# Two attention layers around a routed top-2 expert mixture with gated updates

A Trainium2 kernel in raw Bass, and a series of changes to it. Each change is traced through the code, then its result is given.

The kernel runs in stages, each an `nc.Block()` with one program per engine: `setup`, attention layer 0, `experts`, `middle` and attention layer 1. Attention splits the queries, keys and row maxima into three bf16 parts, stacks them by DMA into three rotating buffers of `qs` and `ks`, and takes a maximum pass and an exponential pass over PSUM ring slots. `experts` streams 72 slot tiles through a software pipeline with eight `xg` buffers and two slots for most intermediates, and scatters the weighted rows to `v.mixed`. `middle` adds the two expert rows of each token, applies the gates and a layer norm, and clears the stack buffers `v.qs[:, 1:3]` and `v.ks[:, 1]` for layer 1. Within a stage, counting semaphores order every hand-over between engines.

## The inputs

The reference program's inputs, by name, type and shape:

~~~text
L0_attn_x: float32 [16, 256, 128]
L0_attn_w_qkv: float32 [128, 384]
L0_attn_b_qkv: float32 [384]
L0_attn_w_out: float32 [128, 128]
L0_attn_b_out: float32 [128]
L0_attn_w1_rpe: float32 [1, 32]
L0_attn_b1_rpe: float32 [32]
L0_attn_w2_rpe: float32 [32, 16]
L0_attn_b2_rpe: float32 [16]
L0_ffn_router_weight: float32 [8, 128]
L0_ffn_router_bias: float32 [8]
L0_ffn_gate_up_proj: float32 [8, 128, 512]
L0_ffn_gate_up_bias: float32 [8, 512]
L0_ffn_down_proj: float32 [8, 256, 128]
L0_ffn_down_bias: float32 [8, 128]
L1_attn_qk_w: float32 [128, 256]
L1_attn_qk_b: float32 [256]
L1_attn_v_w: float32 [128, 128]
L1_attn_cproj_w: float32 [128, 128]
L1_attn_resid_gain: float32 [1, 16, 1, 1]
L1_attn_skip_gain: float32 [1, 16, 1, 1]
L1_attn_centre_gain: float32 [1, 16, 1, 1]
L1_ffn_W: float32 [128, 128]
L1_ffn_b: float32 [128]
L1_ffn_V_r: float32 [128, 32]
L1_ffn_C: float32 [128, 32]
~~~

## The kernel

This version passes the check below. Parts that the changes do not touch are left out, as marked.

~~~python
from contextlib import ExitStack
import concourse.bass as bass
from concourse import mybir
ALU = mybir.AluOpType
ACT = mybir.ActivationFunctionType
F32 = mybir.dt.float32
BF16 = mybir.dt.bfloat16
U32 = mybir.dt.uint32
I32 = mybir.dt.int32
AX = mybir.AxisListType
P = 128
B, T, D = 16, 256, 128
H, HD = 16, 8
Q4 = 4
NT = B * T // P
E, I = 8, 256
TOPK = 2
G = 8
SLOT_TILES = NT * TOPK + E
FLIGHT = 8
SPARE = FLIGHT * P
RPE = 32
RANK = 32
ALPHA, LIMIT = 1.702, 7.0
EPS = 1e-5
QSCALE = float(HD) ** -0.5
NEG = -1.0e30
PARTS = 3
PAIRS = 6
QROWS = PAIRS * HD
REL = 512
TAB = 384
C_EYE, C_MA, C_MB = 0, P, 2 * P
C_UT = 3 * P
C_RANK = C_UT + T + P
C_FLIP = C_RANK + E
C_BEFORE = C_FLIP + 128
C_TILES = C_BEFORE + 128
C_ROWS = C_TILES + NT + SLOT_TILES
C_SPARE = C_ROWS + NT
C_ALL = C_SPARE + FLIGHT
W_LOADS, R_LOADS = 20, 5
PAIR_OF_ONES = float.fromhex("0x1.007f00p+0")
class Step:
    def __init__(self, k, J=0, period=3, count=B):
        self.k, self.J, self.period, self.count = k, J, period, count
    def n(self, d=0):
        return self.k + d + self.period * self.J
    def turn(self, d=0):
        return (self.k + d) // self.period + self.J
    def has(self, d=0):
        return 0 <= self.k + d < self.count
    def buf(self, d=0):
        return (self.k + d) % self.period
class Shared:
    pass
def build(nc, x_in, w_qkv, b_qkv, w_out, b_out, w1_rpe, b1_rpe, w2_rpe, b2_rpe, router_w, router_b,
          gu_w, gu_b, down_w, down_b, qk_w, qk_b, v_w, cproj_w, resid, skip, centre, f_w, f_b, f_v, f_c,
          consts, rel, out):
    with ExitStack() as ctx:
        def sb(name, shape, dt=F32):
            return ctx.enter_context(nc.sbuf_tensor(name, shape, dt))
        def sem(name):
            return ctx.enter_context(nc.semaphore(name))
# ... lines 65 to 71 left out
        v.ps = ctx.enter_context(nc.psum_tensor("ps", [P, 8, 512], F32))
# ... lines 73 to 126 left out
        v.bias_f = nc.dram_tensor("bias_f", (H, REL), F32, kind="Internal")
        v.bias_r = nc.dram_tensor("bias_r", (H, REL), BF16, kind="Internal")
        v.parts_d = nc.dram_tensor("parts_d", (3, 2, PARTS, P, T), BF16, kind="Internal")
        v.bias3_d = nc.dram_tensor("bias3_d", (PARTS, 5 * E, P), BF16, kind="Internal")
        v.slots_in = nc.dram_tensor("slots_in", (SLOT_TILES * P, D + 2), F32, kind="Internal")
        v.mixed = nc.dram_tensor("mixed", (SPARE + TOPK * B * T, D), F32, kind="Internal")
        v.max_d = nc.dram_tensor("max_d", (3, PARTS, 2, H, P), BF16, kind="Internal")
# ... lines 134 to 138 left out
def setup(nc, v):
# ... lines 140 to 165 left out
    NB = H * TAB // 512
# ... lines 167 to 188 left out
    with nc.Block() as block:
# ... lines 190 to 246 left out
        def _(sp):
# ... lines 248 to 287 left out
            for i, src in enumerate((v.bias_r, v.bias_f)):
                sp.dma_start((v.tabA, v.tabB)[i][:], bass.AP(src, 1, [[1, P], [REL, H], [1, TAB]])).then_inc(tab_ld[i], 16)
            sp.wait_ge(eb_parts, 5)
            sp.dma_start(v.bias3_d[:].rearrange("c r n -> r c n"), b3[:]).then_inc(eb_load, 16)
            sp.wait_ge(eb_load, 48)
            sp.wait_ge(zero_tile, 1)
            sp.dma_start(v.slots_in[:, :].rearrange("(t p) d -> p t d", p=P),
                         zero.unsqueeze(1).broadcast_to([P, SLOT_TILES, D + 2])).then_inc(cleared, 16)
            sp.wait_ge(cleared, 16)
        @block.gpsimd
        def _(pool):
            nc.gpsimd.memset(v.zrow[:], 0.0).then_inc(zeroed, 1)
            for buf in range(3):
                nc.gpsimd.memset(v.qs[:, buf].bitcast(F32), 0.0).then_inc(zeroed, 1)
                nc.gpsimd.memset(v.ks[:, buf].bitcast(F32), 0.0).then_inc(zeroed, 1)
            nc.gpsimd.memset(v.vpad[:], 0.0).then_inc(zeroed, 1)
            nc.gpsimd.memset(v.onespad[:], 0.0).then_inc(zeroed, 1)
            pool.wait_ge(zeroed, 9)
            for i in range(4):
                nc.gpsimd.memset(v.onespad[:, i, 8 * i:8 * i + 8], 1.0).then_inc(zeroed, 1)
            pool.wait_ge(zeroed, 13)
            nc.gpsimd.memset(v.ks[32:64].rearrange("p b h t -> p (b h t)").bitcast(F32), PAIR_OF_ONES).then_inc(zeroed, 1)
        @block.vector
        def _(dve):
# ... lines 312 to 315 left out
            dve.wait_ge(r_load, 16 * R_LOADS)
            nc.vector.tensor_scalar(hid[0:RPE, :], relb, rpc[:, 0:1], rpc[:, 1:2], ALU.mult, ALU.add).then_inc(hidden, 1)
            dve.wait_ge(hidden, 1)
            nc.vector.tensor_scalar(hid[0:RPE, :], hid[0:RPE, :], 0.0, None, ALU.max).then_inc(hidden, 1)
# ... lines 320 to 344 left out
            nc.vector.tensor_tensor(v.wvs[:].rearrange("p (h d) -> p h d", d=HD), vw,
                                    gains[:, 1, :].unsqueeze(2).broadcast_to([P, H, HD]), ALU.mult).then_inc(copied, 1)
            nc.vector.scalar_tensor_tensor(v.wv1[:, 1, :].rearrange("p (h d) -> p h d", d=HD), vw, -1.0,
                                           gains[:, 2, :].unsqueeze(2).broadcast_to([P, H, HD]),
                                           ALU.mult, ALU.mult).then_inc(copied, 1)
            dve.wait_ge(eb_load, 32)
            for c in range(PARTS):
                nc.vector.tensor_copy(b3[:, c, :], b40[:]).then_inc(eb_parts, 1)
                if c < PARTS - 1:
                    dve.wait_ge(eb_parts, 2 * c + 1)
                    nc.vector.tensor_tensor(b40[:], b40[:], b3[:, c, :], ALU.subtract).then_inc(eb_parts, 1)
                    dve.wait_ge(eb_parts, 2 * c + 2)
            dve.wait_ge(small_mm, 1)
            nc.vector.tensor_copy(v.rwT[:], ps[:, 2, 8:8 + E]).then_inc(small_cp, 1)
            nc.vector.tensor_scalar(v.cols[:, 0:1], ps[:, 2, 0:1], QSCALE, None, ALU.mult).then_inc(small_cp, 1)
            nc.vector.tensor_copy(v.cols[:, 1:3], ps[:, 2, 1:3]).then_inc(small_cp, 1)
            nc.vector.tensor_scalar(v.cols[:, 3:4], ps[:, 2, 3:4], QSCALE, None, ALU.mult).then_inc(small_cp, 1)
            nc.vector.tensor_copy(v.cols[:, 4:6], ps[:, 2, 4:6]).then_inc(small_cp, 1)
            nc.vector.tensor_copy(fvT, ps[0:RANK, 2, 128:256]).then_inc(small_cp, 1)
            nc.vector.tensor_copy(fcT, ps[0:RANK, 2, 256:384]).then_inc(small_cp, 1)
            dve.wait_ge(small_cp, 7)
            nc.vector.tensor_copy(bvb, v.cols[:, 2:3].broadcast_to([P, P])).then_inc(small_cp, 1)
            dve.wait_ge(small_mm, 2)
            nc.vector.tensor_copy(v.bo[:], ps[:, 3, 0:P]).then_inc(small_cp, 1)
            nc.vector.tensor_copy(v.feff[:], ps[:, 3, P:2 * P]).then_inc(small_cp, 1)
            nc.vector.memset(ones128, 1.0).then_inc(small_cp, 1)
            routing(dve)
        @block.scalar
        def _(act):
            layernorm_scalar(nc, act, v, ln, sq, rs)
            for g in range(G):
                act.wait_ge(tr, g + 1)
                nc.scalar.activation(xnT[:, 512 * g:512 * g + 512], ps[:, 4 + g % 2, :], ACT.Copy).then_inc(trc, 1)
            for k in range(2 * NB):
                act.wait_ge(tab_mm, k + 1)
                n = k % NB
                nc.scalar.activation(tabs[k // NB][:, 512 * n:512 * n + 512], ps[:, 4 + k % 3, :], ACT.Copy).then_inc(tab_cp, 1)
                if k == 2 * NB - 8:
                    act.wait_ge(gaps, 2)
                    ew, gap = rt[:, 6], small[:, 3 * NT:4 * NT]
                    nc.scalar.activation(ew, ew, ACT.Exp).then_inc(ex, 1)
                    nc.scalar.activation(gap, gap, ACT.Exp).then_inc(ex, 1)
        @block.tensor
        def _(pe):
# ... lines 389 to 405 left out
            nc.tensor.matmul(ps[0:RANK, 2, 256:384], fc, eye, start=True, stop=True).then_inc(small_mm, 1)
            pe.wait_ge(small_cp, 1)
            for g in range(G):
                pe.wait_ge(trc, g + 1)
# ... lines 410 to 415 left out
                mm.then_inc(lg, 1)
            pe.wait_ge(small_cp, 8)
            nc.tensor.matmul(ps[:, 3, 0:P], bvb, v.wo0[:], start=True, stop=False)
            nc.tensor.matmul(ps[:, 3, 0:P], v.ones[0:1, 0:P], bor, start=False, stop=True)
# ... lines 420 to 434 left out
def layernorm_ready(g):
    return 7 if g < G // 2 else 13
def layernorm_vector(nc, dve, v, ln, sq, rs, x_load=None):
    for half in range(2):
# ... lines 439 to 442 left out
        if x_load is not None:
            dve.wait_ge(x_load, 16 * (half + 1))
        nc.vector.tensor_reduce(s, xh, AX.X, ALU.add).then_inc(ln, 1)
        dve.wait_ge(ln, n + 1)
        nc.vector.tensor_scalar(m, s, 1.0 / D, None, ALU.mult).then_inc(ln, 1)
        dve.wait_ge(ln, n + 2)
        nc.vector.tensor_tensor(gh, xh, m.unsqueeze(2).broadcast_to([P, 16, D]), ALU.subtract).then_inc(ln, 1)
        dve.wait_ge(sq, half + 1)
        nc.vector.tensor_reduce(var, v.squares, AX.X, ALU.add).then_inc(ln, 1)
        dve.wait_ge(rs, half + 1)
        nc.vector.reciprocal(r, r).then_inc(ln, 1)
        dve.wait_ge(ln, n + 5)
        nc.vector.tensor_tensor(gh, gh, r.unsqueeze(2).broadcast_to([P, 16, D]), ALU.mult).then_inc(ln, 1)
def layernorm_scalar(nc, act, v, ln, sq, rs):
    for half in range(2):
# ... lines 458 to 461 left out
        nc.scalar.activation(v.stat[:, 2, a], v.stat[:, 1, a], ACT.Sqrt, bias=v.eps[:, 0:1], scale=1.0 / D).then_inc(rs, 1)
def pipeline(eng, body, first, loop, rounds, last, period, count):
    for k in range(first, loop):
        body(Step(k, 0, period, count))
    with eng.Fori(0, rounds) as J:
        for r in range(period):
            body(Step(loop + r, J, period, count))
    for k in range(loop + period * rounds, last + 1):
        body(Step(k, 0, period, count))
def experts(nc, v):
# ... lines 472 to 494 left out
    a_done = sem("ex_a_done")
    a_full, a_evac = sem("ex_a_full"), sem("ex_a_evac")
    dn_full, y_evac = sem("ex_dn_full"), sem("ex_y_evac")
    def run(eng, body):
        pipeline(eng, body, -1, 7, 8, SLOT_TILES + 3, FLIGHT, SLOT_TILES)
    with nc.Block() as block:
        @block.sync
        def _(sp):
            def body(s):
                if s.has(1):
                    b = s.buf(1)
                    if s.has(-7):
                        turn = 16 * (s.turn(-7) + 1)
                        sp.wait_ge(y_store[b], turn if isinstance(turn, int) else sp.snap(sp.to_reg(turn)))
                    sp.dma_start(xg[:, b, :], v.slots_in[bass.ds(s.n(1) * P, P), :]).then_inc(x_load[b], 16)
            run(sp, body)
        @block.tensor
        def _(pe):
            def expert(s, d):
                return nc.tensor.value_load(v.owner[0:1, bass.ds(s.n(d), 1)], min_val=0, max_val=E - 1)
            def body(s):
                if s.has(1):
                    b = s.buf(1)
                    pe.wait_ge(x_load[b], 16 * (s.turn(1) + 1))
                    if s.has(-1):
                        pe.wait_ge(x_evac, s.n(-1) + 1)
                    nc.tensor.transpose(ps[:, 2 + b % 2, 0:P], xg[:, b, 0:D], eye).then_inc(x_full, 1)
                if s.has(-2):
                    b = s.buf(-2) % 2
                    pe.wait_ge(a_done, s.n(-2) + 1)
                    if s.has(-4):
                        pe.wait_ge(a_evac, s.n(-4) + 1)
                    for c in range(2):
                        mm = nc.tensor.transpose(ps[:, 4 + b, P * c:P * c + P], ac[:, b, P * c:P * c + P], eye)
                    mm.then_inc(a_full, 1)
                if s.has():
                    b = s.buf() % 2
                    e = expert(s, 0)
                    if s.k == 0:
                        pe.wait_ge(ones_set, 1)
                    pe.wait_ge(x_evac, s.n() + 1)
                    if s.has(-2):
                        pe.wait_ge(clipped, 2 * (s.n(-2) + 1))
                    nc.tensor.matmul(ps[:, b, :], xgT[:, b, :], wgu[:, bass.ds(e, 1), :].rearrange("p a n -> p (a n)"),
                                     start=True, stop=False)
                    nc.tensor.matmul(ps[:, b, :], onesb, gub[:, bass.ds(e, 1), :].rearrange("p a n -> p (a n)"),
                                     start=False, stop=True).then_inc(gu_full, 1)
                if s.has(-3):
                    b = s.buf(-3) % 2
                    e = expert(s, -3)
                    pe.wait_ge(a_evac, s.n(-3) + 1)
                    if s.has(-5):
                        pe.wait_ge(y_evac, 2 * (s.n(-5) + 1))
                    o = ps[:, 6 + b, 0:D]
                    for c in range(2):
                        nc.tensor.matmul(o, acT[:, b, P * c:P * c + P],
                                         wdn[:, bass.ds(e, 1), c, :].rearrange("p a n -> p (a n)"), start=(c == 0), stop=False)
                    nc.tensor.matmul(o, onesb, dnb[:, bass.ds(e, 1), :].rearrange("p a n -> p (a n)"),
                                     start=False, stop=True).then_inc(dn_full, 1)
            run(pe, body)
        @block.scalar
        def _(act):
            def body(s):
                if s.has(1):
                    b = s.buf(1) % 2
                    act.wait_ge(x_full, s.n(1) + 1)
                    if s.has(-1):
                        act.wait_ge(gu_full, s.n(-1) + 1)
                    nc.scalar.activation(xgT[:, b, :], ps[:, 2 + b, 0:P], ACT.Copy).then_inc(x_evac, 1)
                if s.has(-2):
                    b = s.buf(-2) % 2
                    act.wait_ge(a_full, s.n(-2) + 1)
                    if s.has(-4):
                        act.wait_ge(dn_full, s.n(-4) + 1)
                    nc.scalar.activation(acT[:, b, :], ps[:, 4 + b, 0:I], ACT.Copy).then_inc(a_evac, 1)
                if s.has():
                    b = s.buf() % 2
                    act.wait_ge(clipped, 2 * s.n() + 1)
                    if s.has(-2):
                        act.wait_ge(glu, s.n(-2) + 1)
                    nc.scalar.activation(sg[:, b, :], gt[:, b, :], ACT.Sigmoid, scale=ALPHA).then_inc(sig, 1)
            run(act, body)
        @block.vector
        def _(dve):
            nc.vector.memset(onesb, 1.0).then_inc(ones_set, 1)
            def body(s):
                if s.has():
                    b = s.buf() % 2
                    dve.wait_ge(gu_full, s.n() + 1)
                    if s.has(-2):
                        dve.wait_ge(glu, s.n(-2) + 1)
                        dve.wait_ge(a_done, s.n(-2) + 1)
                    nc.vector.tensor_scalar(gt[:, b, :], ps[:, b, 0:I], LIMIT, None, ALU.min).then_inc(clipped, 1)
                    nc.vector.tensor_scalar(up[:, b, :], ps[:, b, I:2 * I], LIMIT, -LIMIT, ALU.min, ALU.max
                                            ).then_inc(clipped, 1)
                if s.has(-1):
                    b = s.buf(-1) % 2
                    dve.wait_ge(glu, s.n(-1) + 1)
                    dve.wait_ge(clipped, 2 * (s.n(-1) + 1))
                    if s.has(-3):
                        dve.wait_ge(a_full, s.n(-3) + 1)
                    nc.vector.scalar_tensor_tensor(ac[:, b, :], up[:, b, :], 1.0, gl[:, b, :], ALU.add, ALU.mult
                                                   ).then_inc(a_done, 1)
                if s.has(-3):
                    dve.wait_ge(dn_full, s.n(-3) + 1)
                    if s.has(-7):
                        dve.wait_ge(y_store[s.buf(-7)], 16 * (s.turn(-7) + 1))
                    b = s.buf(-3)
                    nc.vector.tensor_tensor(rows[:, b:b + 1], xg[:, b, D:D + 1], cst[:, C_SPARE + b:C_SPARE + b + 1], ALU.max
                                            ).then_inc(y_evac, 1)
                    nc.vector.tensor_scalar(yo[:, b % 4, :], ps[:, 6 + b % 2, 0:D], xg[:, b, D + 1:D + 2], None, ALU.mult
                                            ).then_inc(y_evac, 1)
            run(dve, body)
        @block.gpsimd
        def _(pool):
            def body(s):
                if s.has(-4):
                    pool.wait_ge(y_evac, 2 * (s.n(-4) + 1))
                if s.has():
                    b = s.buf() % 2
                    pool.wait_ge(sig, s.n() + 1)
                    if s.has(-2):
                        pool.wait_ge(a_done, s.n(-2) + 1)
                    nc.gpsimd.tensor_tensor(gl[:, b, :], gt[:, b, :], sg[:, b, :], ALU.mult).then_inc(glu, 1)
                if s.has(-4):
                    b = s.buf(-4)
                    nc.gpsimd.indirect_dma_start(v.mixed[:, :], bass.IndirectOffsetOnAxis(ap=rows[:, b:b + 1], axis=0),
                                                 yo[:, b % 4, :], None).then_inc(y_store[b], 16)
            run(pool, body)
            for b in range(FLIGHT):
                pool.wait_ge(y_store[b], 16 * (SLOT_TILES // FLIGHT))
def middle(nc, v):
    sem = v.sem
# ... lines 628 to 641 left out
    def tiles(a, g):
        return a[:, 4 * g:4 * g + 4, :]
    def four(a):
        return a.rearrange("p (t d) -> p t d", d=D)
    with nc.Block() as block:
        @block.sync
        def _(sp):
            for g in range(G):
                if g >= 4:
                    sp.wait_ge(res, 4 * (g - 4) + 1)
                for k in range(TOPK):
                    first = SPARE + B * T * k + 4 * P * g
                    sp.dma_start(four(ys[:, g % 4, k]),
                                 v.mixed[first:first + 4 * P, :].rearrange("(c p) d -> p c d", p=P)).then_inc(got[g % 4], 16)
        @block.gpsimd
        def _(pool):
            for g in range(G + 1):
                if g in (2, 3):
                    nc.gpsimd.memset(v.qs[:, g - 1].bitcast(F32), 0.0).then_inc(cleared, 1)
                if g == 4:
                    nc.gpsimd.memset(v.ks[:, 1].bitcast(F32), 0.0).then_inc(cleared, 1)
                if g < G:
                    y, z = ys[:, g % 4, 0], ys[:, g % 4, 1]
                    pool.wait_ge(got[g % 4], 32 * (g // 4 + 1))
                    nc.gpsimd.tensor_tensor(y, y, z, ALU.add).then_inc(mix, 1)
                    pool.wait_ge(mix, 2 * g + 1)
                    nc.gpsimd.tensor_tensor(four(z), four(y), tiles(gate, g), ALU.mult).then_inc(mix, 1)
                if g >= 1:
                    z = ys[:, (g - 1) % 4, 1]
                    pool.wait_ge(s1, g)
                    pool.wait_ge(mix, 2 * g)
                    nc.gpsimd.tensor_tensor(z, z, sgm[:, (g - 1) % 2], ALU.mult).then_inc(scaled, 1)
            pool.wait_ge(cleared, 3)
            pool.wait_ge(scaled, G)
            nc.gpsimd.memset(v.ks[32:64, 1].bitcast(F32), PAIR_OF_ONES).then_inc(cleared, 1)
        @block.vector
        def _(dve):
            nc.vector.memset(v.eps[:], EPS).then_inc(eps_set, 1)
            def residual(g):
                n = 4 * g
                dve.wait_ge(scaled, g + 1)
                nc.vector.tensor_tensor(tiles(x, g), tiles(x, g), four(ys[:, g % 4, 1]), ALU.add).then_inc(res, 1)
                dve.wait_ge(res, n + 1)
                nc.vector.tensor_reduce(stat[:, 0, 4 * g:4 * g + 4], tiles(x, g), AX.X, ALU.add).then_inc(res, 1)
                dve.wait_ge(res, n + 2)
                nc.vector.tensor_scalar(stat[:, 3, 4 * g:4 * g + 4], stat[:, 0, 4 * g:4 * g + 4], 1.0 / D, None, ALU.mult
                                        ).then_inc(res, 1)
                dve.wait_ge(res, n + 3)
                nc.vector.tensor_tensor(tiles(gate, g), tiles(x, g),
                                        stat[:, 3, 4 * g:4 * g + 4].unsqueeze(2).broadcast_to([P, 4, D]), ALU.subtract
                                        ).then_inc(res, 1)
            def variance(g):
                dve.wait_ge(sqd, g + 1)
                nc.vector.tensor_reduce(stat[:, 1, 4 * g:4 * g + 4], four(sqr[:, g % 2]), AX.X, ALU.add).then_inc(var, 1)
            def normalise(g):
                r = stat[:, 2, 4 * g:4 * g + 4]
                dve.wait_ge(sqt, g + 1)
                nc.vector.reciprocal(r, r).then_inc(nrm, 1)
                dve.wait_ge(nrm, 2 * g + 1)
                nc.vector.tensor_tensor(tiles(gate, g), tiles(gate, g), r.unsqueeze(2).broadcast_to([P, 4, D]), ALU.mult
                                        ).then_inc(nrm, 1)
            def silu(g):
                dve.wait_ge(s2, g + 1)
                nc.vector.tensor_tensor(tiles(gate, g), four(ps[:, 4 + g % 4, :]), tiles(gate, g), ALU.mult).then_inc(gd, 1)
            for g in range(G + 3):
                for stage, lag in ((residual, 0), (normalise, 2), (variance, 1), (silu, 3)):
                    if 0 <= g - lag < G:
                        stage(g - lag)
        @block.scalar
        def _(act):
            def mixture_sigmoid(g):
                act.wait_ge(mix, 2 * g + 1)
                if g >= 2:
                    act.wait_ge(scaled, g - 1)
                nc.scalar.activation(sgm[:, g % 2], ys[:, g % 4, 0], ACT.Sigmoid).then_inc(s1, 1)
            def square(g):
                act.wait_ge(res, 4 * g + 4)
                if g >= 2:
                    act.wait_ge(var, g - 1)
                nc.scalar.activation(four(sqr[:, g % 2]), tiles(gate, g), ACT.Square).then_inc(sqd, 1)
            def root(g):
                act.wait_ge(var, g + 1)
                nc.scalar.activation(stat[:, 2, 4 * g:4 * g + 4], stat[:, 1, 4 * g:4 * g + 4], ACT.Sqrt,
                                     bias=v.eps[:, 0:1], scale=1.0 / D).then_inc(sqt, 1)
            def transposed(g):
                act.wait_ge(tr, g + 1)
                nc.scalar.activation(xnT[:, 512 * g:512 * g + 512], ps[:, g % 4, :], ACT.Copy).then_inc(trc, 1)
            def ffn_sigmoid(g):
                act.wait_ge(fm, g + 1)
                nc.scalar.activation(tiles(gate, g), four(ps[:, 4 + g % 4, :]), ACT.Sigmoid).then_inc(s2, 1)
            act.wait_ge(eps_set, 1)
            for g in range(-1, G + 3):
                for stage, lag in ((mixture_sigmoid, -1), (ffn_sigmoid, 3), (square, 0), (root, 1), (transposed, 2)):
                    if 0 <= g - lag < G:
                        stage(g - lag)
        @block.tensor
        def _(pe):
            for g in range(G):
                pe.wait_ge(nrm, 2 * g + 2)
                if g >= 4:
                    pe.wait_ge(trc, g - 3)
                for c in range(4):
                    mm = nc.tensor.transpose(ps[:, g % 4, P * c:P * c + P], gate[:, 4 * g + c, :], eye)
                mm.then_inc(tr, 1)
                pe.wait_ge(trc, g + 1)
                if g >= 4:
                    pe.wait_ge(gd, g - 3)
                for c in range(4):
                    t = 4 * g + c
                    o = ps[:, 4 + g % 4, D * c:D * c + D]
                    nc.tensor.matmul(o, v.ones[0:1, 0:P], v.fb[:], start=(c == 0), stop=False, skip_group_check=True)
                    mm = nc.tensor.matmul(o, xnT[:, P * t:P * t + P], v.feff[:], start=False, stop=True,
                                          skip_group_check=True)
                mm.then_inc(fm, 1)
class Units:
# ... lines 757 to 762 left out
    def exists(self, k, kind):
        return 0 <= (k if kind == "A" else k - 1) < B
    def slot(self, k, pos):
        return (len(self.order) * k + pos) % 3
    def before(self, k, pos):
        n = len(self.order) * k + pos - 3
        while n >= 0:
# ... lines 770 to 775 left out
def attention(nc, v, layer):
    U = Units(8 if layer == 0 else 6)
    NU = U.count
# ... lines 779 to 787 left out
    def sem(name):
        return v.sem(f"l{layer}_{name}")
# ... lines 790 to 801 left out
    part_st = [sem(f"part_st{i}") for i in range(3)]
    stack_ld = [sem(f"stack_ld{i}") for i in range(3)]
    max_st = [sem(f"max_st{i}") for i in range(3)]
    max_ld = [sem(f"max_ld{i}") for i in range(3)]
    if layer == 0:
        sorted_in = sem("sorted_in")
        labelled = sem("labelled")
    else:
        e_full, e_evac = sem("e_full"), sem("e_evac")
        fin_done = sem("fin")
        out_st = [sem(f"out_st{i}") for i in range(3)]
    STACK_DMAS = 10
    LOOP = 3
    MISC = ["QK", "V", "E", "Y", "M"] if layer else ["QK", "V", "Y", "M"]
    LAG = {"QK": 1, "V": 0, "E": -2, "Y": -2, "M": 0}
    EVAC = {"QK": qk_evac, "V": v_evac, "Y": y_evac, "M": mt_evac}
    if layer:
        EVAC["E"] = e_evac
    COUNT = {"QK": 2, "V": 3 if layer else 2, "E": 1, "Y": 1, "M": 1}
    def misc_free(eng, s, use):
        at = MISC.index(use)
        for back in range(0, -3, -1):
            for m in reversed(MISC[:at] if back == 0 else MISC):
                if s.has(back + LAG[m]):
                    eng.wait_ge(EVAC[m], COUNT[m] * (s.n(back + LAG[m]) + 1))
                    return
    def heads_of(kind, j):
        if layer == 0:
            return range(4 * (j // 2), 4 * (j // 2) + 4), j % 2, T
        if j < 4:
            return range(4 * j, 4 * j + 4), (1 if kind == "A" else 0), T
        return range(8 * (j - 4), 8 * (j - 4) + 8), (0 if kind == "A" else 1), P
    def emit(eng, body):
        pipeline(eng, body, -1, LOOP, 4, B + 1, 3, B)
    with nc.Block() as block:
        @block.sync
        def _(sp):
            def ahead(*counts):
                return [c if isinstance(c, int) else sp.snap(sp.to_reg(c)) for c in counts]
            def stacks(s):
                b = s.buf(1)
                made, stored, scored = ahead(s.n(1) + 1, 16 * (s.turn(1) + 1), NU * (s.n(-2) + 1))
                sp.wait_ge(s3_done, made)
                sp.dma_start(v.parts_d[b].rearrange("a c p t -> p a c t"), qk3[:]).then_inc(part_st[b], 16)
                sp.wait_ge(part_st[b], stored)
                if s.has(-2):
                    sp.wait_ge(full["B"], scored)
                part = v.parts_d[b].rearrange("a c (d h) t -> a (c d) h t", d=HD)
                for row, n in ((0, 3), (3, 2), (5, 1)):
                    sp.dma_start(qs[8 * row:8 * (row + n), b], part[0, 0:8 * n]).then_inc(stack_ld[b], 16)
                for row, c in enumerate((0, 0, 0, 1, 1, 2)):
                    sp.dma_start(ks[8 * row:8 * row + 8, b], part[1, 8 * c:8 * c + 8]).then_inc(stack_ld[b], 16)
                sp.dma_start(qs[QROWS:QROWS + PARTS, b], v.zrow[:].unsqueeze(1).broadcast_to([PARTS, H, T])
                             ).then_inc(stack_ld[b], 16)
            def maxima(s):
# ... lines 857 to 862 left out
                for t in range(2):
                    sp.dma_start(qs[QROWS:QROWS + PARTS, b, :, P * t:P * t + P], v.max_d[b, :, t]
                                 ).then_inc(max_ld[b], 16)
            def body(s):
                if s.has(1):
                    stacks(s)
                if s.has():
                    maxima(s)
# ... lines 871 to 879 left out
            for b in range(3):
                uses = len(range(b, B, 3))
                sp.wait_ge(max_ld[b], 32 * uses)
                if layer:
                    sp.wait_ge(out_st[b], 16 * uses)
        def rest_one(eng, ops, s):
            eng.wait_ge(s1_done, s.n(1) + 1)
            ops.tensor_tensor(qkr[:], qkf[:], qk3[:, :, 0, :], ALU.subtract).then_inc(r1_done, 1)
        def rest_two(eng, ops, s):
            eng.wait_ge(s2_done, s.n(1) + 1)
            ops.tensor_tensor(qk3[:, :, 2, :], qkr[:], qk3[:, :, 1, :], ALU.subtract).then_inc(s3_done, 1)
        @block.gpsimd
        def _(pool):
            if layer == 0:
                for k in range(TOPK):
                    if k:
                        pool.wait_ge(sorted_in, 16 * NT)
                    nc.gpsimd.tensor_copy(v.rows[:, :, D:D + 1], v.rowid[:, k].unsqueeze(2)).then_inc(labelled, 1)
                    nc.gpsimd.tensor_copy(v.rows[:, :, D + 1:D + 2], v.wt[:, k].unsqueeze(2)).then_inc(labelled, 1)
                    pool.wait_ge(labelled, 2 * (k + 1))
                    for t in range(NT):
                        nc.gpsimd.indirect_dma_start(v.slots_in[:, :],
                                                     bass.IndirectOffsetOnAxis(ap=v.place[:, k, t:t + 1], axis=0),
                                                     v.rows[:, t, :], None).then_inc(sorted_in, 16)
                pool.wait_ge(sorted_in, 16 * TOPK * NT)
            def body(s):
                if s.has(1) and (layer or s.k >= LOOP):
                    rest_one(pool, nc.gpsimd, s)
                    rest_two(pool, nc.gpsimd, s)
            emit(pool, body)
        @block.vector
        def _(dve):
            def maximum(s, j, slot):
                heads, t, w = heads_of("A", j)
                dve.wait_ge(full["A"], NU * s.n() + j + 1)
                nc.vector.tensor_reduce(mx[:, s.buf(), t, heads[0]:heads[-1] + 1],
                                        ring[:, slot].rearrange("p (h n) -> p h n", n=w), AX.X, ALU.max
                                        ).then_inc(used["A"], 1)
            def add_bias(s, j, slot):
                heads, c, _ = heads_of("B", j)
                off = P * (1 - c)
                dve.wait_ge(full["B"], NU * s.n(-1) + j + 1)
                if s.has(-2):
                    dve.wait_ge(pv_done, NU * s.n(-2) + j + 1)
                nc.vector.tensor_tensor(probs[:, j, :].rearrange("p (h n) -> p h n", n=T),
                                        ring[:, slot].rearrange("p (h n) -> p h n", n=T),
                                        v.tabB[:, heads[0]:heads[0] + 4, off:off + T], ALU.add).then_inc(used["B"], 1)
            def divide(s):
                b = s.buf(-2)
# ... lines 929 to 933 left out
                if layer == 0:
                    nc.vector.tensor_tensor(on[:], od[:, 0:T], rden[:], ALU.mult).then_inc(on_done, 1)
                else:
                    nc.vector.scalar_tensor_tensor(on[:], od[:, 0:T], cols[:, 5:6], rden[:], ALU.mult, ALU.mult
                                                   ).then_inc(on_done, 1)
            def add_shape(s):
                b = s.buf(-2)
                dve.wait_ge(e_full, s.n(-2) + 1)
                dve.wait_ge(on_done, s.n(-2) + 1)
                nc.vector.tensor_tensor(on[:], misc[:, 0:T], on[:], ALU.add).then_inc(e_evac, 1)
            def maximum_parts(s):
                m = mx[:, s.buf()]
                n = 4 * s.n()
                dve.wait_ge(used["A"], NU * (s.n() + 1))
                if s.has(-1):
                    dve.wait_ge(mt_full, s.n(-1) + 1)
                nc.vector.tensor_scalar(m3[:, 0], m, -1.0, None, ALU.mult).then_inc(max_parts, 1)
                dve.wait_ge(max_parts, n + 1)
                nc.vector.scalar_tensor_tensor(mres[:], m, -1.0, m3[:, 0], ALU.mult, ALU.subtract).then_inc(max_parts, 1)
                dve.wait_ge(max_parts, n + 2)
                nc.vector.tensor_copy(m3[:, 1], mres[:]).then_inc(max_parts, 1)
                dve.wait_ge(max_parts, n + 3)
                nc.vector.tensor_tensor(m3[:, 2], mres[:], m3[:, 1], ALU.subtract).then_inc(max_parts, 1)
            def project(s):
                y = yt[:].rearrange("p (c d) -> p c d", c=2)
                o = misc[:, 0:T].rearrange("p (c d) -> p c d", c=2)
                dve.wait_ge(y_full, s.n(-2) + 1)
                g = gate[:, bass.ds(s.n(-2) * 2, 2), :]
                if layer == 0:
                    if s.k == 2:
                        dve.wait_ge(sorted_in, 16 * TOPK * NT)
                    nc.vector.tensor_tensor(g, o, v.bo[:].unsqueeze(1).broadcast_to([P, 2, D]), ALU.add).then_inc(y_evac, 1)
                else:
                    xt = x[:, bass.ds(s.n(-2) * 2, 2), :]
                    if s.has(-3):
                        dve.wait_ge(out_st[s.buf(-3)], 16 * (s.turn(-3) + 1))
                    nc.vector.tensor_tensor(y, o, g, ALU.mult).then_inc(y_evac, 1)
                    dve.wait_ge(y_evac, s.n(-2) + 1)
                    nc.vector.tensor_tensor(y, xt, y, ALU.add).then_inc(fin_done, 1)
            def body(s):
                if s.has(-2):
                    divide(s)
                for pos, (kind, j) in enumerate(U.order):
                    if U.exists(s.k, kind):
                        (maximum if kind == "A" else add_bias if layer == 0 else lambda *a: None)(s, j, U.slot(s.k, pos))
                    if kind == "A" and j == NU - 1 and s.has():
                        maximum_parts(s)
                    if layer and pos == 4 and s.has(-2):
                        add_shape(s)
                    if layer == 0 and s.has(1):
                        if pos == 1 and s.k < LOOP:
                            rest_one(dve, nc.vector, s)
                        if pos == 4 and s.k < LOOP:
                            rest_two(dve, nc.vector, s)
                    if pos == 7 and s.has(-2):
                        project(s)
                if layer == 0 and s.k == B:
                    dve.wait_ge(full["A"], NU * B)
                    nc.vector.memset(v.biases.bitcast(F32), 0.0).then_inc(v.b_zero, 1)
            emit(dve, body)
        @block.scalar
        def _(act):
            def parts_one(s):
                b = s.buf(1)
                act.wait_ge(qk_full, s.n(1) + 1)
# ... lines 999 to 1005 left out
                if s.has():
                    act.wait_ge(part_st[s.buf()], 16 * (s.turn() + 1))
                nc.scalar.activation(qk3[:, :, 0, :], qkf[:], ACT.Copy).then_inc(s1_done, 1)
            def parts_two(s):
# ... lines 1010 to 1027 left out
            def max_rows(s):
                b = s.buf()
                act.wait_ge(mt_full, s.n() + 1)
                if s.has(-1):
                    act.wait_ge(max_st[s.buf(-1)], 16 * (s.turn(-1) + 1))
                nc.scalar.activation(mT[:], misc[0:PARTS * 2 * H, 0:P // 2].bitcast(BF16), ACT.Copy).then_inc(mt_evac, 1)
            def exponential(s, j, slot):
# ... lines 1035 to 1042 left out
            def store(s):
                b = s.buf(-2)
                act.wait_ge(fin_done, s.n(-2) + 1)
                act.dma_start(v.out[bass.ds(s.n(-2), 1)].rearrange("b (c p) d -> p (b c) d", p=P),
                             yt[:].rearrange("p (c d) -> p c d", c=2)).then_inc(out_st[b], 16)
            def body(s):
                if s.has():
                    if s.has(-1):
                        act.wait_ge(v_full, s.n(-1) + 1)
                    nc.scalar.activation(xb[:], xnT[:, bass.ds(s.n() * T, T)], ACT.Copy).then_inc(xb_done, 1)
                for pos, (kind, j) in enumerate(U.order):
                    if kind == "B" and U.exists(s.k, kind):
                        exponential(s, j, U.slot(s.k, pos))
                    if pos == 1 and s.has(1):
                        parts_one(s)
                    if pos == 4 and s.has(1):
                        parts_two(s)
                    if pos == 4 and s.has():
                        values(s)
                if layer and s.has(-2):
                    store(s)
                if s.has():
                    max_rows(s)
            emit(act, body)
        @block.tensor
        def _(pe):
            def batch_tokens(s, d):
                return xnT[:, bass.ds(s.n(d) * T, T)]
            def slot_free(s, pos):
                former = U.before(s.k, pos)
                if former:
# ... lines 1074 to 1139 left out
            def body(s):
                if s.has(-2):
                    values(s, -2, NU - 2)
                    values(s, -2, NU - 1)
                for pos, (kind, j) in enumerate(U.order):
                    if pos == 1 and s.has(1):
                        misc_free(pe, s, "QK")
                        for a in range(2):
                            mm = nc.tensor.matmul(misc[:, T * a:T * a + T], wqk[:, a, :], batch_tokens(s, 1),
                                                  start=True, stop=True)
                        mm.then_inc(qk_full, 1)
                    if pos == 4 and s.has():
                        misc_free(pe, s, "V")
                        pe.wait_ge(xb_done, s.n() + 1)
                        n = P if layer == 0 else 2 * P
                        w = v.wv0[:] if layer == 0 else v.wv1[:].rearrange("p a n -> p (a n)")
                        for c in range(2):
                            mm = nc.tensor.matmul(misc[:, n * c:n * c + n], xb[:, P * c:P * c + P], w,
                                                  start=True, stop=True)
                        mm.then_inc(v_full, 1)
                    if layer and pos == 5 and s.has(-2):
                        misc_free(pe, s, "E")
                        nc.tensor.matmul(misc[:, 0:T], v.wvs[:], batch_tokens(s, -2), start=True, stop=False,
                                         skip_group_check=True)
                        vc = vcen[:, s.buf(-2)]
                        nc.tensor.matmul(misc[:, 0:T], vc[:, 0], cst[:, C_UT:C_UT + T], start=False, stop=False,
                                         skip_group_check=True)
                        nc.tensor.matmul(misc[:, P:T], vc[:, 1], cst[:, C_UT + T:C_UT + T + P], start=False, stop=True,
                                         skip_group_check=True).then_inc(e_full, 1)
                    if pos == 7 and s.has(-2):
                        misc_free(pe, s, "Y")
                        pe.wait_ge(on_done, s.n(-2) + 1)
                        for c in range(2):
                            mm = nc.tensor.matmul(misc[:, D * c:D * c + D], on[:, P * c:P * c + P], wo[:],
                                                  start=True, stop=True)
                        mm.then_inc(y_full, 1)
                    if U.exists(s.k, kind):
                        (first_pass if kind == "A" else second_pass)(s, pos, j)
                    if kind == "B" and j >= 2 and s.has(-1):
                        values(s, -1, j - 2)
                if s.has():
                    misc_free(pe, s, "M")
                    pe.wait_ge(max_parts, 4 * (s.n() + 1))
                    nc.tensor.transpose(misc[0:PARTS * 2 * H, 0:P // 2].bitcast(BF16),
                                        m3[:].rearrange("p c t h -> p (c t h)"), eyeb[:]).then_inc(mt_full, 1)
            emit(pe, body)
_INS = ['L0_attn_x', 'L0_attn_w_qkv', 'L0_attn_b_qkv', 'L0_attn_w_out', 'L0_attn_b_out', 'L0_attn_w1_rpe',
# ... lines 1187 to 1212 left out
def kernel(**inputs):
# ... lines 1214 to 1221 left out
    for name, a in given.items():
        a = _np.ascontiguousarray(a)
        arrays[f"in_{name}_dram"] = a
        args.append(nc.dram_tensor(f"in_{name}_dram", a.shape, _mybir.dt.from_np(a.dtype), kind="ExternalInput").ap())
    shape = inputs["L0_attn_x"].shape
    args.append(nc.dram_tensor("out_0_dram", shape, _mybir.dt.float32, kind="ExternalOutput").ap())
# ... lines 1228 to 1231 left out
~~~

## The check

Each version is built for the chip and then run in the instruction-level simulator with its race detector on. The run must end, and the outputs must be finite and agree with the reference within bounds. A version can fail by a data race (a PSUM bank conflict among them), a semaphore race, a deadlock, NaN or inf, wrong values, a read of memory that it has not written, or a refusal by the build. The simulator fills memory that was never written with NaN and refuses most reads of bytes that still belong to an earlier tile.

## Change 1, to the kernel above

~~~diff
--- before.py
+++ after.py
@@ -355,14 +355,13 @@
                     nc.vector.tensor_tensor(b40[:], b40[:], b3[:, c, :], ALU.subtract).then_inc(eb_parts, 1)
                     dve.wait_ge(eb_parts, 2 * c + 2)
             dve.wait_ge(small_mm, 1)
-            nc.vector.tensor_copy(v.rwT[:], ps[:, 2, 8:8 + E]).then_inc(small_cp, 1)
             nc.vector.tensor_scalar(v.cols[:, 0:1], ps[:, 2, 0:1], QSCALE, None, ALU.mult).then_inc(small_cp, 1)
             nc.vector.tensor_copy(v.cols[:, 1:3], ps[:, 2, 1:3]).then_inc(small_cp, 1)
             nc.vector.tensor_scalar(v.cols[:, 3:4], ps[:, 2, 3:4], QSCALE, None, ALU.mult).then_inc(small_cp, 1)
             nc.vector.tensor_copy(v.cols[:, 4:6], ps[:, 2, 4:6]).then_inc(small_cp, 1)
             nc.vector.tensor_copy(fvT, ps[0:RANK, 2, 128:256]).then_inc(small_cp, 1)
             nc.vector.tensor_copy(fcT, ps[0:RANK, 2, 256:384]).then_inc(small_cp, 1)
-            dve.wait_ge(small_cp, 7)
+            dve.wait_ge(small_cp, 6)
             nc.vector.tensor_copy(bvb, v.cols[:, 2:3].broadcast_to([P, P])).then_inc(small_cp, 1)
             dve.wait_ge(small_mm, 2)
             nc.vector.tensor_copy(v.bo[:], ps[:, 3, 0:P]).then_inc(small_cp, 1)
~~~

The change removes the copy of `ps[:, 2, 8:8 + E]` into `v.rwT` and lowers the Vector engine's following wait on `small_cp` from 7 to 6. Two things are to be checked: whether every other wait on `small_cp`, such as the Tensor engine's for 1 and 8, is still reached by the increments meant for it, and whether `v.rwT` is written before anything reads it.

Without the copy, the scaling of `v.cols[:, 0:1]` makes `small_cp` 1, the three other `v.cols` writes make it 4, `fvT` 5 and `fcT` 6, so the Vector engine's wait at 6 is met. `bvb` then makes it 7. The Tensor engine's `pe.wait_ge(small_cp, 8)` before the matmul on `bvb` needs one more. The eighth is now the copy to `v.bo`, behind `dve.wait_ge(small_mm, 2)`. That copy reads `ps[:, 3, 0:P]`, which the Tensor engine's printed matmuls write only after its wait for 8. The two waits form a circle.

An earlier fault is met first. `pe.wait_ge(small_cp, 1)` and the loop ending in `mm.then_inc(lg, 1)` stand ahead of the wait for 8. The first increment used to mean that `v.rwT` was copied; now the `v.cols[:, 0:1]` scaling supplies it. The removed line is the only printed writer of `v.rwT`. The loop's other printed wait, on `trc`, comes from the Scalar engine's copies, so the router product of the first group, in the lines left out of that loop, reads `v.rwT` while it is still unwritten.

Verdict: it reads memory that it has not written, or goes out of bounds.

Result: the version read memory that it had not written, or went out of bounds.

~~~text
RuntimeError: Attempt to read data for sbuf tensor rwT (id: 29) accessed memory that's uninitialized
~~~

## Change 2, to the kernel above

~~~diff
--- before.py
+++ after.py
@@ -578,6 +578,14 @@
         def _(dve):
             nc.vector.memset(onesb, 1.0).then_inc(ones_set, 1)
             def body(s):
+                if s.has(-1):
+                    b = s.buf(-1) % 2
+                    dve.wait_ge(glu, s.n(-1) + 1)
+                    dve.wait_ge(clipped, 2 * (s.n(-1) + 1))
+                    if s.has(-3):
+                        dve.wait_ge(a_full, s.n(-3) + 1)
+                    nc.vector.scalar_tensor_tensor(ac[:, b, :], up[:, b, :], 1.0, gl[:, b, :], ALU.add, ALU.mult
+                                                   ).then_inc(a_done, 1)
                 if s.has():
                     b = s.buf() % 2
                     dve.wait_ge(gu_full, s.n() + 1)
@@ -656,10 +664,6 @@
         @block.gpsimd
         def _(pool):
             for g in range(G + 1):
-                if g in (2, 3):
-                    nc.gpsimd.memset(v.qs[:, g - 1].bitcast(F32), 0.0).then_inc(cleared, 1)
-                if g == 4:
-                    nc.gpsimd.memset(v.ks[:, 1].bitcast(F32), 0.0).then_inc(cleared, 1)
                 if g < G:
                     y, z = ys[:, g % 4, 0], ys[:, g % 4, 1]
                     pool.wait_ge(got[g % 4], 32 * (g // 4 + 1))
@@ -671,8 +675,9 @@
                     pool.wait_ge(s1, g)
                     pool.wait_ge(mix, 2 * g)
                     nc.gpsimd.tensor_tensor(z, z, sgm[:, (g - 1) % 2], ALU.mult).then_inc(scaled, 1)
-            pool.wait_ge(cleared, 3)
-            pool.wait_ge(scaled, G)
+            nc.gpsimd.memset(v.qs[:, 1:3].bitcast(F32), 0.0).then_inc(cleared, 1)
+            nc.gpsimd.memset(v.ks[:, 1].bitcast(F32), 0.0).then_inc(cleared, 1)
+            pool.wait_ge(cleared, 2)
             nc.gpsimd.memset(v.ks[32:64, 1].bitcast(F32), PAIR_OF_ONES).then_inc(cleared, 1)
         @block.vector
         def _(dve):
@@ -832,7 +837,7 @@
             return range(4 * j, 4 * j + 4), (1 if kind == "A" else 0), T
         return range(8 * (j - 4), 8 * (j - 4) + 8), (0 if kind == "A" else 1), P
     def emit(eng, body):
-        pipeline(eng, body, -1, LOOP, 4, B + 1, 3, B)
+        pipeline(eng, body, -1, 3, 4, B + 1, 3, B)
     with nc.Block() as block:
         @block.sync
         def _(sp):
@@ -902,11 +907,12 @@
                                                      bass.IndirectOffsetOnAxis(ap=v.place[:, k, t:t + 1], axis=0),
                                                      v.rows[:, t, :], None).then_inc(sorted_in, 16)
                 pool.wait_ge(sorted_in, 16 * TOPK * NT)
-            def body(s):
-                if s.has(1) and (layer or s.k >= LOOP):
-                    rest_one(pool, nc.gpsimd, s)
-                    rest_two(pool, nc.gpsimd, s)
-            emit(pool, body)
+            else:
+                def body(s):
+                    if s.has(1):
+                        rest_one(pool, nc.gpsimd, s)
+                        rest_two(pool, nc.gpsimd, s)
+                emit(pool, body)
         @block.vector
         def _(dve):
             def maximum(s, j, slot):
~~~

The change adds an `ac` block at the head of the Vector body in `experts`, moves `middle`'s Pool memsets to the end, and confines the Pool's `rest_one` and `rest_two` to layer 1. Two things are to be checked: whether `a_done` rises once per tile, as its waiters count, and whether every layer 0 batch has an engine issuing the work that raises `r1_done` and `s3_done`.

The new block and the old one both run under `if s.has(-1):` and both end in `.then_inc(a_done, 1)`, so each tile raises `a_done` by two. The Tensor engine waits for `s.n(-2) + 1`, one per tile. At step 3 it waits for 2, which tile 0 alone supplies, so it can transpose tile 1's `ac` before that is written. This race lies in `experts`, which loads `v.slots_in`; layer 0's Pool scatters those rows, so layer 0 runs first.

In layer 0 the Vector engine still calls `rest_one` and `rest_two` only for `s.k < LOOP`, with `LOOP = 3`: steps -1 to 2, batches 0 to 3. The Pool's calls now stand under `else:`, for layer 1. `r1_done` and `s3_done` stop at 4.

At step 3 `stacks` waits for `s3_done` at `s.n(1) + 1`, which is 5, and no instruction is left to raise it. The SP never stores batch 4, so `part_st[1]` stays at 16, no stack of batch 4 is loaded, and the engines that depend on it park. Layer 0 deadlocks.

Verdict: it deadlocks.

Result: the version deadlocked.

~~~text
DeadlockException: Deadlock detected!
simulate(): machine quiescent with 6 timeline(s) still parked — deadlock:
  The program has branches, so an instruction said to be still to come may never run.
  Core 0: ACT is stuck at I-1680 (Activation, kernel.py:1017): l0_r1 (Sem149) is 4 and must be >= 5. Everything found on this core that adds to it has run; DVE I-1071 (TensorTensor, kernel.py:892) is the last in program order.
  Core 0: SP is stuck at I-654 (DMACopy, kernel.py:850): l0_s3 (Sem151) is 4 and must be >= 5. Everything found on this core that adds to it has run; DVE I-1080 (TensorTensor, kernel.py:895) is the last in program order.
[cut]
~~~

## Change 3, to the kernel above

~~~diff
--- before.py
+++ after.py
@@ -656,10 +656,6 @@
         @block.gpsimd
         def _(pool):
             for g in range(G + 1):
-                if g in (2, 3):
-                    nc.gpsimd.memset(v.qs[:, g - 1].bitcast(F32), 0.0).then_inc(cleared, 1)
-                if g == 4:
-                    nc.gpsimd.memset(v.ks[:, 1].bitcast(F32), 0.0).then_inc(cleared, 1)
                 if g < G:
                     y, z = ys[:, g % 4, 0], ys[:, g % 4, 1]
                     pool.wait_ge(got[g % 4], 32 * (g // 4 + 1))
@@ -671,8 +667,9 @@
                     pool.wait_ge(s1, g)
                     pool.wait_ge(mix, 2 * g)
                     nc.gpsimd.tensor_tensor(z, z, sgm[:, (g - 1) % 2], ALU.mult).then_inc(scaled, 1)
-            pool.wait_ge(cleared, 3)
-            pool.wait_ge(scaled, G)
+            nc.gpsimd.memset(v.qs[:, 1:3].bitcast(F32), 0.0).then_inc(cleared, 1)
+            nc.gpsimd.memset(v.ks[:, 1].bitcast(F32), 0.0).then_inc(cleared, 1)
+            pool.wait_ge(cleared, 2)
             nc.gpsimd.memset(v.ks[32:64, 1].bitcast(F32), PAIR_OF_ONES).then_inc(cleared, 1)
         @block.vector
         def _(dve):
~~~

The change gathers the Pool's zero memsets of `v.qs` and `v.ks` in `middle` after its loop, and replaces the waits on `cleared` at 3 and `scaled` at `G` with `cleared` at 2. Two things are to be checked: whether no engine still uses the bytes of `v.qs[:, 1:3]` and `v.ks[:, 1]` when they are zeroed, and whether zeroing `v.ks[:, 1]` finishes before `PAIR_OF_ONES` is written.

In the printed lines of `middle` only the Pool's memsets name `v.qs` and `v.ks`, and only the Pool waits on `cleared`. The kernel zeroes these buffers at `g` of 2, 3 and 4, when all four slots of `ys` and both of `sgm` and `sqr` are still in rotation, with no other engine held back for it. So nothing that `middle` uses from those trips on lies in these bytes. The new memsets come later in the same program, after the last trip, and cover the same buffers: `1:3` of `v.qs` and 1 of `v.ks`. Layer 1 reads them in a later Block.

Before the wait, `cleared` gets exactly two increments, one per zero memset, so 2 means both are complete. The Trainium skill's page "GPSIMD Engine Reference" states that an instruction completes only when all eight cores are done, so the zeros of partitions 32 to 63 have landed before `PAIR_OF_ONES` is written. Each core takes its instructions in strict FIFO order, so the last `scaled` product is complete too, and `scaled` still reaches 8 for `residual`.

Verdict: it passes the check.

Result: the version passed the check.

## Change 4, to the kernel above

~~~diff
--- before.py
+++ after.py
@@ -504,15 +504,21 @@
                 if s.has(1):
                     b = s.buf(1)
                     if s.has(-7):
-                        turn = 16 * (s.turn(-7) + 1)
-                        sp.wait_ge(y_store[b], turn if isinstance(turn, int) else sp.snap(sp.to_reg(turn)))
+                        done = 2 * (s.n(-7) + 1)
+                        sp.wait_ge(y_evac, done if isinstance(done, int) else sp.snap(sp.to_reg(done)))
                     sp.dma_start(xg[:, b, :], v.slots_in[bass.ds(s.n(1) * P, P), :]).then_inc(x_load[b], 16)
             run(sp, body)
         @block.tensor
         def _(pe):
+            held = {}
             def expert(s, d):
-                return nc.tensor.value_load(v.owner[0:1, bass.ds(s.n(d), 1)], min_val=0, max_val=E - 1)
+                key = (s.k + d, id(s.J))
+                if key not in held:
+                    held[key] = nc.tensor.value_load(v.owner[0:1, bass.ds(s.n(d), 1)], min_val=0, max_val=E - 1)
+                return held[key]
             def body(s):
+                if s.has():
+                    e = expert(s, 0)
                 if s.has(1):
                     b = s.buf(1)
                     pe.wait_ge(x_load[b], 16 * (s.turn(1) + 1))
~~~

The change makes the `xg` reload in `experts` wait on `y_evac` instead of `y_store`, and caches each `value_load` of `v.owner` in `held`, loading it at the start of the step. Two things are to be checked: whether all readers of `xg[:, b, :]` have finished at the awaited `y_evac` count, and whether each value reused from `held` still names the expert of tile `s.n(d)`.

Tile n lies in `xg[:, b, :]` with b = n % 8. Its readers are the transpose of `xg[:, b, 0:D]` and the two Vector instructions on columns `D` and `D + 1`, which raise `y_evac` to 2n + 1 and 2n + 2. At step k the SP overwrites tile k - 7 and waits for `2 * (s.n(-7) + 1)`, that tile's second increment. The Vector pair itself waits for `dn_full`, which follows the tile's transpose through `x_full`, `x_evac` and `gu_full`. The scatter reads `rows` and `yo`, and the Vector engine still waits on `y_store` before rewriting them. All three readers are done.

`held` is keyed by `s.k + d` and `id(s.J)`. The `Fori` body has k of 7 to 14 under one J. Keys 4 to 6 are loaded at d = -3, keys 7 to 14 at d = 0; keys 7 to 11 are reused three steps later in the same pass, for tile k - 3 + 8J. Straight code uses keys 0 to 6 before and 68 to 71 after, so none collide. No printed instruction of `experts` writes `v.owner`.

Verdict: it passes the check.

Result: the version passed the check.
